# A change to a kernel

A Trainium2 kernel in raw Bass. Each change is traced through the code before it is run; then its result is given, and at the end why.

## The inputs

From the reference program:

~~~python
kernel_name = 'mk_hybrid_d1_jaxref_r8_39ab5f'
~~~

The reference program's inputs, by name, type and shape:

~~~text
L0_attn_a_content: float32 [4, 1024, 128]
L0_attn_a_Wq: float32 [128, 128]
L0_attn_a_Wk: float32 [128, 128]
L0_attn_a_Wv: float32 [128, 128]
L0_attn_b_w_qkv: float32 [384, 128]
L0_attn_b_w_out: float32 [128, 128]
L0_attn_b_b_out: float32 [128]
L0_ffn_router_w: float32 [128, 8]
L0_ffn_expert_bias: float32 [8]
L0_ffn_w1: float32 [8, 128, 128]
L0_ffn_w2: float32 [8, 128, 128]
L0_ffn_w3: float32 [8, 128, 128]
L0_ffn_sw1: float32 [128, 128]
L0_ffn_sw2: float32 [128, 128]
L0_ffn_sw3: float32 [128, 128]
~~~

## The kernel

This version passes the check below. Parts that the changes do not touch are left out, as marked.

~~~python
from contextlib import ExitStack
import numpy as np
import concourse.bass as bass
from concourse import mybir
F32 = mybir.dt.float32
BF16 = mybir.dt.bfloat16
ALU = mybir.AluOpType
ACT = mybir.ActivationFunctionType
AX = mybir.AxisListType
P = 128
B = 4
S = 1024
D = 128
HD = 8
NG = 4
GH = 4
GR = GH * HD
NT = S // P
# ... lines 19 to 24 stand in the diff
PARTS = 3
PR = 32
MAXROW = PARTS * PR
VW = (HD + 1) * GH
EPS = 1e-5
SCALE = float(HD) ** -0.5
DMA = 16
class Buffers:
    pass
def allocate(nc, ctx):
    m = Buffers()
    def sb(name, shape, dt=F32):
        return ctx.enter_context(nc.sbuf_tensor(name, shape, dt))
    m.x = sb("x", [P, TILES * D])
    m.attn = sb("attn", [P, TILES * D])
    m.ident = sb("ident", [P, P])
    m.w_q = sb("w_q", [P, 2, 2, D])
    m.w_v = sb("w_v", [P, D])
    m.w_out = sb("w_out", [P, D])
    m.b_out = sb("b_out", [P, D])
    m.rope = m.attn[:, 0:2 * S].rearrange("p (k s) -> p k s", k=2)
    m.w_router = sb("w_router", [P, E])
    m.e_bias = sb("e_bias", [P, E])
    m.w1 = sb("w1", [P, NE, D])
    m.w2 = sb("w2", [P, NE, D])
    m.w3 = sb("w3", [P, NE, D])
    m.gates = sb("gates", [P, TILES, NE])
# ... lines 52 to 60 stand in the diff
    m.room = m.probs[:, :, :, :].rearrange("p a h s -> p (a h s)")
    m.vg = sb("vg", [P, NG, NT, VW])
    m.causal = sb("causal", [P, P])
    m.w01 = sb("w01", [P, HD + 1])
    m.ps_one = ctx.enter_context(nc.psum_tensor("ps_one", [P, 2, CHUNK], F32))
    m.ps_two = ctx.enter_context(nc.psum_tensor("ps_two", [P, 2, 2 * CHUNK], F32))
    m.ps_sum = ctx.enter_context(nc.psum_tensor("ps_sum", [P, 2, CHUNK], F32))
    m.q_parts = nc.dram_tensor("q_parts", (B, PARTS, P, S), BF16, kind="Internal").ap()
    m.k_parts = nc.dram_tensor("k_parts", (B, PARTS, P, S), BF16, kind="Internal").ap()
    m.v_rows = nc.dram_tensor("v_rows", (B, NG, NT, P, GR), F32, kind="Internal").ap()
    return m
def tile_cols(tile):
    return bass.ds(tile * D, D)
def chunk_cols(chunk):
    return bass.ds(chunk * CHUNK, CHUNK)
# ... lines 76 to 107 stand in the diff
            pool.memset(m.expo[:, :], -0.5)
            pool.memset(m.vg[:, :, :, GR:VW], 1.0)
            pool.memset(m.gates[:, :, E:NE], 1.0)
            pool.wait_ge(cleared, 3)
            pool.affine_select(out=m.causal[:, :], in_=m.causal[:, :], compare_op=ALU.is_ge, fill=0.0,
                               base=0, pattern=[[1, P]], channel_multiplier=-1)
            pool.affine_select(out=m.ident[:, :], in_=m.ident[:, :], compare_op=ALU.not_equal, fill=1.0,
                               base=0, pattern=[[-1, P]], channel_multiplier=1)
# ... lines 116 to 125 stand in the diff
        return ctx.enter_context(nc.semaphore(f"{tag}_{name}"))
# ... lines 127 to 132 stand in the diff
    s.turned = sem("turned")
    s.xt_done = sem("xt_done")
# ... lines 135 to 299 stand in the diff
        def sem(name):
# ... lines 301 to 307 stand in the diff
        max_loaded = sem("max_loaded")
        t_filled = sem("t_filled")
        exp_done = sem("exp_done")
# ... lines 311 to 314 left out
        passed = sem("passed")
        passed_dve = sem("passed_dve")
# ... lines 317 to 324 left out
        block = ctx.enter_context(nc.Block())
# ... lines 326 to 346 left out
        def over_groups(eng, body):
            body(0, 0, n_groups, True)
            with eng.Fori(0, B - 1) as b:
                for g in range(1, NG):
                    body(b, g, NG, False)
                body(b + 1, 0, NG, False)
            for g in range(1, NG):
# ... lines 354 to 371 stand in the diff
                    sp.dma_start(m.qx[MAXROW + c:MAXROW + c + 1, g, :, :].rearrange("p h (t q) -> p (h t) q", q=P),
                                 mparts[:, c, :]).then_inc(max_loaded, DMA)
            def body(b, g, n_left, first):
                n = b * NG + g
# ... lines 376 to 386 stand in the diff
        def _(pool):
            def split_max(n, count, first=False):
                hold(pool, two_read, count, passed)
# ... lines 390 to 393 left out
                pool.tensor_tensor(left[:, :], turned_max[:, :], mparts[:, 0, :], ALU.subtract).then_inc(split, 1)
# ... lines 395 to 397 left out
                pool.tensor_tensor(mparts[:, 2, :], left[:, :], mparts[:, 1, :], ALU.subtract).then_inc(split, 1)
            def body(b, g, n_left, first):
                n = b * NG + g
                for jj, j in enumerate(order):
                    if masked_after:
                        pool.wait_ge(exp_done, (n * STEPS + jj * GH + GH) * 2)
                        if not (first and jj < 2):
                            pool.wait_ge(pv_done, n * STEPS + 4 * (jj - 1))
                        pool.tensor_tensor(pdiag[:, jj % 2, :, :], m.probs[:, jj % 4, :, j * P:(j + 1) * P],
                                           m.causal[:, :].unsqueeze(1).to_broadcast([P, GH, P]),
                                           ALU.mult).then_inc(masked, 1)
                    if jj == 5 and n_left >= 2:
                        done = min(STEPS - NT + 2, scores_beside(n_left)) + (0 if first else 1) + 1
                        split_max(n + 1, uses_before(n, n_left, first) + done)
# ... lines 412 to 414 left out
        def _(act):
            def copy_sums(n, half):
                act.wait_ge(pv_done, (n + 1) * STEPS - 2 * (1 - half))
                act.activation(sums[:, half * CHUNK:(half + 1) * CHUNK], m.ps_sum[:, half, :],
                               ACT.Copy).then_inc(o_copied, 1)
            def body(b, g, n_left, first):
                n = b * NG + g
                for jj in range(NT):
                    if not (first and jj < 4):
                        act.wait_ge(pv_done, n * STEPS + 4 * (jj - 3))
                    for hh in range(GH):
                        for half in range(2):
                            act.wait_ge(t_filled, (n * STEPS + jj * GH + hh) * 2 + half + 1)
                            act.activation(m.probs[:, jj % 4, hh, half * CHUNK:(half + 1) * CHUNK],
                                           m.ps_one[:, half, :], ACT.Exp, scale=SCALE).then_inc(exp_done, 1)
                        if not first and (jj, hh) in ((0, 2), (1, 0)):
                            copy_sums(n - 1, jj)
            over_groups(act, body)
            for half in range(2):
                copy_sums(n_groups - 1, half)
        @block.vector
        def _(dve):
# ... lines 437 to 461 left out
            def body(b, g, n_left, first):
                n = b * NG + g
                for k, (_, kind, v) in enumerate(uses(n_left, first)):
                    count, slot = uses_before(n, n_left, first) + k, (slot_of(g, first) + k) % 2
                    if kind == "score":
                        ahead, hh, i = score_step(v)
                        take_max((g + ahead) % 2, hh, i, slot, count)
                    elif kind == "sums":
                        finish(n - 1, *((b, g - 1) if g else (b - 1, NG - 1)), slot, count)
                    else:
                        copy_max(slot, count, n + 1)
# ... lines 473 to 480 left out
        def _(pe):
# ... lines 482 to 501 left out
            def weigh(n, g, jj, quarter, first):
# ... lines 503 to 519 left out
                for k, (kind, q0, q1) in enumerate(pieces):
                    rows = HD if kind == "diagonal" else HD + 1
                    for hh in range(GH):
                        w = m.w01[:, :] if kind == "ones" else m.vg[:, g, j, hh:hh + GH * (rows - 1) + 1:GH]
                        src = pdiag[:, jj % 2, hh, :] if kind == "diagonal" else m.probs[:, jj % 4, hh, q0:q1]
                        last = pe.matmul(m.ps_sum[32 * hh:32 * hh + rows, half, q0 - half * CHUNK:q1 - half * CHUNK],
                                         w, src, start=jj == 0 and quarter % 2 == 0 and k == 0,
                                         stop=jj == NT - 1 and k == len(pieces) - 1, skip_group_check=True)
                last.then_inc(pv_done, 1)
            def body(b, g, n_left, first):
# ... lines 530 to 540 left out
                for step in range(STEPS):
                    jj, hh = divmod(step, GH)
                    exponents(jj, hh, 0)
                    while k < len(todo) and todo[k][0] == step:
                        _, kind, v = todo[k]
                        count, slot = uses_before(n, n_left, first) + k, (slot_of(g, first) + k) % 2
                        if kind == "score":
                            ahead, sh, i = score_step(v)
                            sg = (g + ahead) % NG
                            if sh == 0 and i == 0:
                                pe.wait_ge(group_loaded[sg], DMA * LOADS * (b + (g + ahead) // NG + 1))
# ... lines 552 to 563 left out
            for v in range(STEPS + NT):
                if v % STEPS == 0:
                    pe.wait_ge(group_loaded[v // STEPS], DMA * LOADS)
# ... lines 567 to 572 left out
            for quarter in range(4):
                weigh(n_groups - 1, NG - 1, NT - 1, quarter, False)
            turn_sums(n_groups - 1, uses_in_all % 2, uses_in_all)
# ... lines 576 to 620 stand in the diff
        s = norm_semaphores(nc, ctx, f"{layer}r")
        kept = sem("kept")
        scored, taken = sem("scored"), sem("taken")
        step, exped, ranked = sem("step"), sem("exped"), sem("ranked")
        room = m.room[:, B * S:]
        def scratch(n):
            return room[:, n * TILES * E:(n + 1) * TILES * E].rearrange("p (t e) -> p t e", e=E)
        logits, prob, sel, eq, rank, hot, sel2, hot2 = (scratch(n) for n in range(8))
        small = room[:, 8 * TILES * E:8 * TILES * E + 4 * TILES].rearrange("p (k t) -> p k t", k=4)
# ... lines 630 to 673 stand in the diff
            def chain(ins):
# ... lines 675 to 681 stand in the diff
            chain(dve.tensor_reduce(small[:, 1, :], prob, AX.X, ALU.add))
            chain(dve.reciprocal(small[:, 1, :], small[:, 1, :]))
            chain(dve.tensor_tensor(prob, prob, wide(1), ALU.mult))
            bias = m.e_bias[:, :].unsqueeze(1).to_broadcast([P, TILES, E])
            chain(dve.tensor_tensor(sel, prob, bias, ALU.add))
            dve.wait_ge(ranked, E)
# ... lines 688 to 697 left out
def experts(nc, m, xt_all, layer, out):
    last_layer = out is not None
    with ExitStack() as ctx:
        def sem(name):
            return ctx.enter_context(nc.semaphore(f"{layer}e_{name}"))
        h_done = sem("h_done")
        s_done = sem("s_done")
        a_done = sem("a_done")
        y_done = sem("y_done")
        acc_done = sem("acc_done")
# ... lines 708 to 713 stand in the diff
        silu = room[:, 0:1024].rearrange("p (k n) -> p k n", k=2)
        hid = room[:, 1024:2048].rearrange("p (k n) -> p k n", k=2)
        acc = room[:, 2048:3072].rearrange("p (k n) -> p k n", k=2)
        gate = room[:, 3072:3072 + 2 * CT * NE].rearrange("p (k t e) -> p k t e", k=2, t=CT)
        block = ctx.enter_context(nc.Block())
        gates_flat = m.gates[:, :, :].rearrange("p t e -> p (t e)")
        @block.tensor
        def _(pe):
# ... lines 722 to 727 left out
            def output(b, k):
                e = k % NE
                pe.wait_ge(a_done, b * (2 * NE) + k + 1)
                if k >= 2:
                    pe.wait_ge(acc_done, (b * (2 * NE) + k - 1) * CT)
                for t in range(CT):
                    last = pe.matmul(m.ps_one[:, k % 2, t * D:(t + 1) * D], hid[:, k % 2, t * P:(t + 1) * P],
                                     m.w2[:, e, :], start=True, stop=True, skip_group_check=True)
                last.then_inc(y_done, 1)
            with pe.Fori(0, B) as b:
# ... lines 738 to 742 left out
                pe.wait_ge(acc_done, (b + 1) * (2 * NE * CT))
        @block.scalar
        def _(act):
            with act.Fori(0, B) as b:
                for k in range(2 * NE):
                    act.wait_ge(h_done, b * (2 * NE) + k + 1)
                    act.activation(silu[:, k % 2, :], m.ps_two[:, k % 2, 0:CHUNK], ACT.Silu).then_inc(s_done, 1)
        @block.vector
        def _(dve):
            def begin(b, h):
# ... lines 753 to 755 left out
                dve.tensor_copy(acc[:, h, :], m.x[:, chunk_cols(chunk)]).then_inc(begun, 1)
                dve.tensor_copy(gate[:, h, :, :].rearrange("p t e -> p (t e)"),
                                gates_flat[:, bass.ds(chunk * (CT * NE), CT * NE)]).then_inc(begun, 1)
            def gather(b, k):
# ... lines 760 to 766 left out
                for t in range(CT):
                    part = acc[:, h, t * D:(t + 1) * D]
                    dve.scalar_tensor_tensor(part, m.ps_one[:, k % 2, t * D:(t + 1) * D], gate[:, h, t, e:e + 1],
                                             part, ALU.mult, ALU.add).then_inc(acc_done, 1)
                if e == NE - 1:
# ... lines 772 to 777 stand in the diff
                        begin(b, k // NE)
                    dve.wait_ge(s_done, b * (2 * NE) + k + 1)
                    dve.tensor_tensor(hid[:, k % 2, :], silu[:, k % 2, :], m.ps_two[:, k % 2, CHUNK:2 * CHUNK],
                                      ALU.mult).then_inc(a_done, 1)
# ... lines 782 to 784 left out
        if last_layer:
            @block.sync
            def _(sp):
                sp.sem_inc(acc_free, 2)
                rows = out.rearrange("b (h t p) d -> p b h t d", p=P, t=CT)
                with sp.Fori(0, B) as b:
                    for h in range(2):
                        sp.wait_ge(acc_done, (b * (2 * NE) + (h + 1) * NE) * CT)
                        sp.dma_start(rows[:, bass.ds(b, 1), h, :, :].rearrange("p b t d -> p (b t) d"),
                                     acc[:, h, :].rearrange("p (t d) -> p t d", t=CT)).then_inc(stored[h], DMA)
                        sp.wait_ge(stored[h], DMA * (b + 1))
                        sp.sem_inc(acc_free, 1)
def build(nc, a, out):
# ... lines 798 to 814 stand in the diff
def _layout(i):
    perm = np.arange(D).reshape(NG, GH, HD).transpose(0, 2, 1).reshape(-1)
    swap = np.roll(np.arange(D).reshape(NG, GH, HD), HD // 2, axis=2).transpose(0, 2, 1).reshape(-1)
# ... lines 818 to 829 left out
def _rope_tables():
    half = HD // 2
# ... lines 832 to 834 left out
    rows = np.stack([np.concatenate([cos, cos]), np.concatenate([-sin, sin])])
    rows = np.broadcast_to(rows[:, None, :, None, :], (2, NG, 2 * half, GH, S)).reshape(2, P, S)
# ... lines 837 to 848 left out
~~~

## The check

Each version is built for the chip and then run in the instruction-level simulator with its race detector on. The run must end, and the outputs must be finite and agree with the reference within bounds. A version can fail by a data race, a semaphore race, a deadlock, NaN or inf, wrong values, a read of memory that it has not written, or a refusal by the build. The simulator fills memory that was never written with NaN and refuses most reads of bytes that still belong to an earlier tile.

## Change 1, to the kernel above

~~~diff
--- before.py
+++ after.py
@@ -19,6 +19,7 @@
 TILES = B * NT
 CHUNK = 512
 CT = CHUNK // P
+CHUNKS = B * S // CHUNK
 HALVES = S // CHUNK
 E = 8
 NE = E + 1
@@ -52,9 +53,10 @@
     m.xn = sb("xn", [P, 2, CHUNK])
     m.xt = sb("xt", [P, 2, CHUNK])
     m.stats = sb("stats", [P, 2, CT, 6])
-    m.mv = sb("mv", [P, 2, CT, 2])
-    m.rstd = sb("rstd", [P, 2, CT])
-    m.expo = sb("expo", [P, CT])
+    m.mv_chunk = sb("mv_chunk", [P, 2, CT * 2])
+    m.mv = sb("mv", [P, TILES * 2])
+    m.rstd = sb("rstd", [P, TILES])
+    m.expo = sb("expo", [P, TILES])
     m.qx = sb("qx", [P, NG, GH, S], BF16)
     m.kx = sb("kx", [P, NG, GH, S], BF16)
     m.probs = sb("probs", [P, 4, GH, S])
@@ -76,32 +78,52 @@
 def hold(eng, sem, value, passed):
     eng.wait_ge(sem, value)
     eng.sem_inc(passed, 1)
+def over_chunks(eng, body, lead=0, start=0):
+    pairs = (CHUNKS - lead - start) // 2
+    def run(t, low, high):
+        body(t, low, lambda k: low + k >= 0 and high + k < CHUNKS)
+    for t in range(-lead, start):
+        run(t, t, t)
+    with eng.Fori(0, pairs) as i:
+        for h in range(2):
+            run(i * 2 + (start + h), start + h, start + h + 2 * pairs - 2)
+    for t in range(start + 2 * pairs, CHUNKS):
+        run(t, t, t)
+def moments(dve, m, s, chunk, low):
+    h = low % 2
+    if low > 0:
+        hold(dve, s.stats_kept, chunk, s.passed_dve)
+    for t in range(CT):
+        dve.bn_stats(m.stats[:, h, t, :], m.x[:, tile_cols(chunk * CT + t)]).then_inc(s.moments, 1)
+    hold(dve, s.moments, chunk * CT + CT, s.passed_dve)
+    for t in range(CT):
+        dve.bn_aggr(m.mv_chunk[:, h, t * 2:t * 2 + 2], m.stats[:, h, t, :]).then_inc(s.stats_done, 1)
+    hold(dve, s.stats_done, chunk * CT + CT, s.passed_dve)
+    dve.tensor_copy(m.mv[:, bass.ds(chunk * (CT * 2), CT * 2)], m.mv_chunk[:, h, :]).then_inc(s.stats_kept, 1)
 def setup(nc, m, a):
     with ExitStack() as ctx:
+        x_loaded = [ctx.enter_context(nc.semaphore(f"x_loaded{b}")) for b in range(B)]
         loaded = ctx.enter_context(nc.semaphore("loaded"))
         cleared = ctx.enter_context(nc.semaphore("cleared"))
         zeroed = ctx.enter_context(nc.semaphore("zeroed"))
+        s = norm_semaphores(nc, ctx, "s")
         block = ctx.enter_context(nc.Block())
         loads = [
-            (m.x[:, :].rearrange("p (t d) -> p t d", d=D), a["x"].rearrange("b (t p) d -> p (b t) d", p=P)),
             (m.w_q[:, 0, 0, :], a["a_wq"]),
             (m.w_q[:, 1, 0, :], a["a_wk"]),
             (m.w_v[:, :], a["a_wv"]),
-            (m.w_out[:, :], a["b_wout"]),
-            (m.b_out[:, :], a["b_bias"].partition_broadcast(P)),
-            (m.w_router[:, :], a["router"]),
-            (m.e_bias[:, :], a["e_bias"].partition_broadcast(P)),
         ]
-        for w, routed, shared in ((m.w1, "w1", "sw1"), (m.w3, "w3", "sw3"), (m.w2, "w2", "sw2")):
-            loads.append((w[:, 0:E, :], a[routed].rearrange("e i o -> i e o")))
-            loads.append((w[:, E, :], a[shared]))
         @block.sync
         def _(sp):
+            for b in range(B):
+                sp.dma_start(m.x[:, b * NT * D:(b + 1) * NT * D].rearrange("p (t d) -> p t d", d=D),
+                             a["x"][b, :, :].rearrange("(t p) d -> p t d", p=P)).then_inc(x_loaded[b], DMA)
             for out, src in loads:
                 sp.dma_start(out, src).then_inc(loaded, DMA)
             sp.wait_ge(loaded, DMA * len(loads))
         @block.gpsimd
         def _(pool):
+            pool.memset(m.kx[:, :, :, :].bitcast(F32), 0.0).then_inc(zeroed, 1)
             pool.memset(m.ident[:, :], 0.0).then_inc(cleared, 1)
             pool.memset(m.w01[:, :], 0.0).then_inc(cleared, 1)
             pool.memset(m.causal[:, :], 1.0).then_inc(cleared, 1)
@@ -116,10 +138,12 @@
             pool.memset(m.w01[:, HD:HD + 1], 1.0)
         @block.vector
         def _(dve):
-            dve.memset(m.qx[:, :, :, :], 0.0).then_inc(zeroed, 1)
-            dve.memset(m.kx[:, :, :, :], 0.0).then_inc(zeroed, 1)
+            dve.memset(m.qx[:, :, :, :].bitcast(F32), 0.0)
             dve.memset(m.ps_sum[:, :, :], 0.0)
-            dve.wait_ge(zeroed, 2)
+            for chunk in range(CHUNKS):
+                dve.wait_ge(x_loaded[chunk // HALVES], DMA)
+                moments(dve, m, s, chunk, chunk)
+            dve.wait_ge(zeroed, 1)
             dve.memset(m.kx[MAXROW:MAXROW + PARTS, :, :, :], 1.0)
 def norm_semaphores(nc, ctx, tag):
     def sem(name):
@@ -127,6 +151,7 @@
     s = Buffers()
     s.moments = sem("moments")
     s.stats_done = sem("stats_done")
+    s.stats_kept = sem("stats_kept")
     s.shifted = sem("shifted")
     s.rstd_done = sem("rstd_done")
     s.xn_done = sem("xn_done")
@@ -135,165 +160,200 @@
     s.passed_dve = sem("passed_dve")
     s.passed_pool = sem("passed_pool")
     return s
-def norm_dve_moments(nc, dve, m, s, chunk, h):
+def norm_pool_rstd(pool, m, s):
+    pool.tensor_scalar(m.rstd[:, :], m.mv[:, 1:2 * TILES:2], EPS, 0.0, ALU.add, ALU.add).then_inc(s.shifted, 1)
+    pool.wait_ge(s.shifted, 1)
+    pool.tensor_tensor(m.rstd[:, :], m.rstd[:, :], m.expo[:, :], ALU.pow).then_inc(s.rstd_done, 1)
+def norm_dve_apply(dve, m, s, chunk, low):
+    if low <= 0:
+        dve.wait_ge(s.rstd_done, 1)
+    if low >= 2:
+        dve.wait_ge(s.turned, chunk - 1)
     for t in range(CT):
-        dve.bn_stats(m.stats[:, h, t, :], m.x[:, tile_cols(chunk * CT + t)]).then_inc(s.moments, 1)
-    hold(dve, s.moments, chunk * CT + CT, s.passed_dve)
-    for t in range(CT):
-        dve.bn_aggr(m.mv[:, h, t, :], m.stats[:, h, t, :]).then_inc(s.stats_done, 1)
-def norm_pool_rstd(nc, pool, m, s, chunk, h):
-    hold(pool, s.stats_done, chunk * CT + CT, s.passed_pool)
-    pool.tensor_scalar(m.rstd[:, h, :], m.mv[:, h, :, 1], EPS, 0.0, ALU.add, ALU.add).then_inc(s.shifted, 1)
-    pool.wait_ge(s.shifted, chunk + 1)
-    pool.tensor_tensor(m.rstd[:, h, :], m.rstd[:, h, :], m.expo[:, :], ALU.pow).then_inc(s.rstd_done, 1)
-def norm_dve_apply(nc, dve, m, s, chunk, h):
-    dve.wait_ge(s.stats_done, chunk * CT + CT)
-    dve.wait_ge(s.rstd_done, chunk + 1)
-    for t in range(CT):
-        dve.tensor_scalar(m.xn[:, h, t * P:(t + 1) * P], m.x[:, tile_cols(chunk * CT + t)],
-                          m.mv[:, h, t, 0:1], m.rstd[:, h, t:t + 1],
+        tile = chunk * CT + t
+        dve.tensor_scalar(m.xn[:, low % 2, t * P:(t + 1) * P], m.x[:, tile_cols(tile)],
+                          m.mv[:, bass.ds(tile * 2, 1)], m.rstd[:, bass.ds(tile, 1)],
                           ALU.subtract, ALU.mult).then_inc(s.xn_done, 1)
-def norm_pe_turn(nc, pe, m, s, chunk, h):
+def norm_pe_turn(pe, m, s, chunk, low):
+    h = low % 2
     pe.wait_ge(s.xn_done, chunk * CT + CT)
+    if low >= 2:
+        pe.wait_ge(s.xt_done, chunk - 1)
     for t in range(CT):
         last = pe.transpose(m.ps_one[:, h, t * P:(t + 1) * P], m.xn[:, h, t * P:(t + 1) * P], m.ident[:, :])
     last.then_inc(s.turned, 1)
-def over_chunks(eng, body):
-    with eng.Fori(0, B - 1) as b:
-        for h in range(2):
-            body(b * 2 + h, h, True)
-    for h in range(2):
-        body(2 * (B - 1) + h, h, h == 0)
-def project(nc, m, layer, weights):
+LOADS = 2 * PARTS * PARTS + 1
+def load_group(sp, m, b, g, group_loaded):
+    for p in range(PARTS):
+        for c in range(PARTS):
+            r = p * PR + c * HD
+            for dst, src, part in ((m.qx, m.q_parts, p), (m.kx, m.k_parts, c)):
+                rows = src[bass.ds(b, 1), part, g * GR:(g + 1) * GR, :]
+                sp.dma_start(dst[r:r + HD, g, :, :].rearrange("p h s -> p (h s)"),
+                             rows.rearrange("b (d h) s -> (b d) (h s)", h=GH)).then_inc(group_loaded[g], DMA)
+    sp.dma_start(m.vg[:, g, :, 0:GR],
+                 m.v_rows[bass.ds(b, 1), g, :, :, :].rearrange("b t p r -> p (b t) r")
+                 ).then_inc(group_loaded[g], DMA)
+def project(nc, m, layer, weights, later, group_loaded):
     rope = layer == "b"
     with ExitStack() as ctx:
         def sem(name):
             return ctx.enter_context(nc.semaphore(f"{layer}p_{name}"))
         s = norm_semaphores(nc, ctx, f"{layer}p")
         w_loaded = sem("w_loaded")
+        later_loaded = sem("later_loaded")
         qk_done = sem("qk_done")
         v_done = sem("v_done")
         v_copied = sem("v_copied")
-        turned_q = sem("turned_q")
+        product = sem("product")
         rotated = sem("rotated")
         high = sem("high")
         rest1 = sem("rest1")
         middle = sem("middle")
-        low = sem("low")
+        low_done = sem("low_done")
         stored = [sem(f"stored{h}") for h in range(2)]
         staging_free = sem("staging_free")
         room = m.room
-        rest = room[:, 0:1024]
-        prod_c, prod_s = room[:, 1024:2048], room[:, 2048:3072]
-        full = room[:, 3072:4096]
-        vbuf = room[:, 4096:5120].rearrange("p (h n) -> p h n", h=2)
-        pbuf = room[:, 5120:8192].bitcast(BF16).rearrange("p (h c n) -> p h c n", h=2, c=PARTS)
-        qk = m.ps_two[:, 0, :]
-        qk_swapped = m.ps_two[:, 1, :]
+        prod = room[:, 0:4096].rearrange("p (h k n) -> p h k n", h=2, k=2)
+        rest = room[:, 4096:6144].rearrange("p (h n) -> p h n", h=2)
+        vbuf = room[:, 6144:7168].rearrange("p (h n) -> p h n", h=2)
+        pbuf = room[:, 7168:10240].bitcast(BF16).rearrange("p (h c n) -> p h c n", h=2, c=PARTS)
+        USES = 2 if rope else 1
+        def source(h):
+            return prod[:, h, 0, :] if rope else m.ps_two[:, h, :]
         block = ctx.enter_context(nc.Block())
         @block.sync
         def _(sp):
             for out, src in weights:
                 sp.dma_start(out, src).then_inc(w_loaded, DMA)
+            for out, src in later:
+                sp.dma_start(out, src).then_inc(later_loaded, DMA)
             sp.sem_inc(staging_free, 2)
-            def body(b, h):
+            def store(b, h):
                 chunk = b * 2 + h
-                sp.wait_ge(low, chunk + 1)
-                sp.wait_ge(middle, chunk + 1)
-                for c in range(PARTS):
-                    for i, dst in enumerate((m.q_parts, m.k_parts)):
-                        out = dst[bass.ds(b, 1), c, :, h * CHUNK:(h + 1) * CHUNK].rearrange("b p n -> (b p) n")
-                        sp.dma_start(out, pbuf[:, h, c, i * CHUNK:(i + 1) * CHUNK]).then_inc(stored[h], DMA)
                 sp.wait_ge(v_copied, chunk + 1)
                 for t in range(CT):
                     out = m.v_rows[bass.ds(b, 1), :, h * CT + t, :, :].rearrange("b g p r -> p (b g) r")
                     sp.dma_start(out, vbuf[:, h, t * D:(t + 1) * D].rearrange("p (g r) -> p g r", g=NG)
                                  ).then_inc(stored[h], DMA)
+                for c, part_done in enumerate((high, middle, low_done)):
+                    sp.wait_ge(part_done, chunk + 1)
+                    for i, dst in enumerate((m.q_parts, m.k_parts)):
+                        out = dst[bass.ds(b, 1), c, :, h * CHUNK:(h + 1) * CHUNK].rearrange("b p n -> (b p) n")
+                        sp.dma_start(out, pbuf[:, h, c, i * CHUNK:(i + 1) * CHUNK]).then_inc(stored[h], DMA)
+            def release(b, h):
                 sp.wait_ge(stored[h], (b + 1) * (DMA * (2 * PARTS + CT)))
                 sp.sem_inc(staging_free, 1)
-            with sp.Fori(0, B) as b:
-                for h in range(2):
-                    body(b, h)
+            def pair(b, first=False):
+                store(b, 0)
+                if not first:
+                    release(b - 1, 1)
+                store(b, 1)
+                release(b, 0)
+            pair(0, first=True)
+            pair(1)
+            for g in range(3):
+                load_group(sp, m, 0, g, group_loaded)
+            with sp.Fori(0, B - 2) as b:
+                pair(b + 2)
+            release(B - 1, 1)
+            if later:
+                sp.wait_ge(later_loaded, DMA * len(later))
         @block.gpsimd
         def _(pool):
-            norm_pool_rstd(nc, pool, m, s, 0, 0)
-            def body(chunk, h, more):
-                if more:
-                    norm_pool_rstd(nc, pool, m, s, chunk + 1, 1 - h)
-                if rope:
-                    pool.wait_ge(turned_q, chunk * 2 + 2)
-                    pool.tensor_tensor(full, prod_c, prod_s, ALU.add).then_inc(rotated, 1)
-            over_chunks(pool, body)
+            norm_pool_rstd(pool, m, s)
+            def body(t, low, has):
+                if rope and has(2):
+                    chunk, h = t + 2, low % 2
+                    pool.wait_ge(product, chunk * 2 + 2)
+                    pool.tensor_tensor(prod[:, h, 0, :], prod[:, h, 0, :], prod[:, h, 1, :], ALU.add
+                                       ).then_inc(rotated, 1)
+                if has(0):
+                    h = low % 2
+                    pool.wait_ge(middle, t + 1)
+                    pool.tensor_tensor(pbuf[:, h, 2, :], rest[:, h, :], pbuf[:, h, 1, :], ALU.subtract
+                                       ).then_inc(low_done, 1)
+            over_chunks(pool, body, lead=2)
         @block.vector
         def _(dve):
-            norm_dve_moments(nc, dve, m, s, 0, 0)
-            norm_dve_apply(nc, dve, m, s, 0, 0)
-            def body(chunk, h, more):
-                if more:
-                    norm_dve_moments(nc, dve, m, s, chunk + 1, 1 - h)
-                dve.wait_ge(qk_done, chunk + 1)
-                source = qk
-                if rope:
-                    for n, (ps, out) in enumerate(((qk, prod_c), (qk_swapped, prod_s))):
-                        table = m.rope[:, n, h * CHUNK:(h + 1) * CHUNK].unsqueeze(1).to_broadcast([P, 2, CHUNK])
-                        dve.tensor_tensor(out.rearrange("p (i n) -> p i n", i=2),
-                                          ps.rearrange("p (i n) -> p i n", i=2), table,
-                                          ALU.mult).then_inc(turned_q, 1)
-                    source = full
-                if more:
-                    norm_dve_apply(nc, dve, m, s, chunk + 1, 1 - h)
-                dve.wait_ge(high, chunk + 1)
-                dve.tensor_tensor(rest, source, pbuf[:, h, 0, :], ALU.subtract).then_inc(rest1, 1)
-                dve.wait_ge(middle, chunk + 1)
-                dve.wait_ge(rest1, chunk + 1)
-                dve.tensor_tensor(pbuf[:, h, 2, :], rest, pbuf[:, h, 1, :], ALU.subtract).then_inc(low, 1)
-                dve.wait_ge(low, chunk + 1)
-            over_chunks(dve, body)
+            def body(t, low, has):
+                if has(3):
+                    norm_dve_apply(dve, m, s, t + 3, low + 3)
+                if rope and has(1):
+                    chunk, h = t + 1, (low + 1) % 2
+                    if low + 1 <= 0:
+                        dve.wait_ge(w_loaded, DMA * len(weights))
+                    if low + 1 >= 2:
+                        dve.wait_ge(rest1, chunk - 1)
+                    for n in range(2):
+                        dve.wait_ge(qk_done, chunk * 2 + n + 1)
+                        half = low + 1 & 1
+                        table = m.rope[:, n, half * CHUNK:(half + 1) * CHUNK].unsqueeze(1).to_broadcast([P, 2, CHUNK])
+                        dve.tensor_tensor(prod[:, h, n, :].rearrange("p (i n) -> p i n", i=2),
+                                          m.ps_two[:, n, :].rearrange("p (i n) -> p i n", i=2), table,
+                                          ALU.mult).then_inc(product, 1)
+                if has(0):
+                    h = low % 2
+                    dve.wait_ge(high, t + 1)
+                    if low >= 2:
+                        dve.wait_ge(low_done, t - 1)
+                    dve.tensor_tensor(rest[:, h, :], source(h), pbuf[:, h, 0, :], ALU.subtract).then_inc(rest1, 1)
+            over_chunks(dve, body, lead=3, start=2)
         @block.scalar
         def _(act):
-            def body(chunk, h, more):
-                act.wait_ge(s.turned, chunk + 1)
-                act.activation(m.xt[:, h, :], m.ps_one[:, h, :], ACT.Copy).then_inc(s.xt_done, 1)
-                act.wait_ge(staging_free, chunk + 1)
-                if rope:
-                    act.wait_ge(rotated, chunk + 1)
-                else:
-                    act.wait_ge(qk_done, chunk + 1)
-                act.activation(pbuf[:, h, 0, :], full if rope else qk, ACT.Copy).then_inc(high, 1)
-                act.wait_ge(v_done, chunk + 1)
-                act.activation(vbuf[:, h, :], m.ps_sum[:, h, :], ACT.Copy).then_inc(v_copied, 1)
-                act.wait_ge(rest1, chunk + 1)
-                act.activation(pbuf[:, h, 1, :], rest, ACT.Copy).then_inc(middle, 1)
-            over_chunks(act, body)
+            def body(t, low, has):
+                if has(3):
+                    h = (low + 3) % 2
+                    act.wait_ge(s.turned, t + 4)
+                    act.activation(m.xt[:, h, :], m.ps_one[:, h, :], ACT.Copy).then_inc(s.xt_done, 1)
+                if has(1):
+                    chunk, h = t + 1, (low + 1) % 2
+                    act.wait_ge(staging_free, chunk + 1)
+                    act.wait_ge(v_done, chunk + 1)
+                    act.activation(vbuf[:, h, :], m.ps_sum[:, h, :], ACT.Copy).then_inc(v_copied, 1)
+                    if rope:
+                        act.wait_ge(rotated, chunk + 1)
+                    else:
+                        act.wait_ge(qk_done, chunk + 1)
+                    act.activation(pbuf[:, h, 0, :], source(h), ACT.Copy).then_inc(high, 1)
+                if has(0):
+                    h = low % 2
+                    act.wait_ge(rest1, t + 1)
+                    act.activation(pbuf[:, h, 1, :], rest[:, h, :], ACT.Copy).then_inc(middle, 1)
+            over_chunks(act, body, lead=3)
         @block.tensor
         def _(pe):
-            pe.wait_ge(w_loaded, DMA * len(weights)) if weights else None
-            def body(chunk, h, more, first=False):
-                norm_pe_turn(nc, pe, m, s, chunk, h)
-                pe.wait_ge(s.xt_done, chunk + 1)
-                for t in range(CT):
-                    last = pe.matmul(m.ps_sum[:, h, t * D:(t + 1) * D], m.xt[:, h, t * P:(t + 1) * P],
-                                     m.w_v[:, :], start=True, stop=True, skip_group_check=True)
-                last.then_inc(v_done, 1)
-                if not first:
-                    pe.wait_ge(turned_q if rope else rest1, chunk * 2 if rope else chunk)
-                for swapped in range(2 if rope else 1):
-                    for i in range(2):
-                        last = pe.matmul(m.ps_two[:, swapped, i * CHUNK:(i + 1) * CHUNK],
-                                         m.w_q[:, i, swapped, :], m.xt[:, h, :], start=True, stop=True)
-                last.then_inc(qk_done, 1)
-            body(0, 0, True, first=True)
-            with pe.Fori(0, B - 1) as b:
-                body(b * 2 + 1, 1, True)
-                body(b * 2 + 2, 0, True)
-            body(2 * B - 1, 1, False)
-def attend(nc, m, layer):
+            def body(t, low, has):
+                if has(1):
+                    norm_pe_turn(pe, m, s, t + 1, low + 1)
+                if has(0):
+                    h = low % 2
+                    if weights and low <= 0:
+                        pe.wait_ge(w_loaded, DMA * len(weights))
+                    pe.wait_ge(s.xt_done, t + 1)
+                    for n in range(USES):
+                        slot = n if rope else h
+                        if rope and low >= 1:
+                            pe.wait_ge(product, t * 2 + n - 1)
+                        if not rope and low >= 2:
+                            pe.wait_ge(rest1, t - 1)
+                        for i in range(2):
+                            last = pe.matmul(m.ps_two[:, slot, i * CHUNK:(i + 1) * CHUNK],
+                                             m.w_q[:, i, n, :], m.xt[:, h, :], start=True, stop=True)
+                        last.then_inc(qk_done, 1)
+                    if low >= 2:
+                        pe.wait_ge(v_copied, t - 1)
+                    for k in range(CT):
+                        last = pe.matmul(m.ps_sum[:, h, k * D:(k + 1) * D], m.xt[:, h, k * P:(k + 1) * P],
+                                         m.w_v[:, :], start=True, stop=True, skip_group_check=True)
+                    last.then_inc(v_done, 1)
+            over_chunks(pe, body, lead=1, start=2)
+def attend(nc, m, layer, group_loaded):
     masked_after = layer == "a"
     n_groups = B * NG
     order = list(range(NT - 1, -1, -1))
     STEPS = NT * GH
     QUARTER = S // 4
-    LOADS = 2 * PARTS * PARTS + 1
     USES = STEPS + 2
     AHEAD = STEPS + 1 + NT
     with ExitStack() as ctx:
@@ -301,7 +361,6 @@
             return ctx.enter_context(nc.semaphore(f"{layer}t_{name}"))
         def sb(name, shape, dt=F32):
             return ctx.enter_context(nc.sbuf_tensor(f"{layer}t_{name}", shape, dt))
-        group_loaded = [sem(f"group_loaded{g}") for g in range(NG)]
         two_filled = sem("two_filled")
         two_read = sem("two_read")
         split = sem("split")
@@ -354,18 +413,6 @@
                 body(B - 1, g, NG - g, False)
         @block.sync
         def _(sp):
-            def load(b, g):
-                for p in range(PARTS):
-                    for c in range(PARTS):
-                        r = p * PR + c * HD
-                        for dst, src, part in ((m.qx, m.q_parts, p), (m.kx, m.k_parts, c)):
-                            rows = src[bass.ds(b, 1), part, g * GR:(g + 1) * GR, :]
-                            sp.dma_start(dst[r:r + HD, g, :, :].rearrange("p h s -> p (h s)"),
-                                         rows.rearrange("b (d h) s -> (b d) (h s)", h=GH)
-                                         ).then_inc(group_loaded[g], DMA)
-                sp.dma_start(m.vg[:, g, :, 0:GR],
-                             m.v_rows[bass.ds(b, 1), g, :, :, :].rearrange("b t p r -> p (b t) r")
-                             ).then_inc(group_loaded[g], DMA)
             def maxima(n, g):
                 sp.wait_ge(split, 4 * n + 4)
                 for c in range(PARTS):
@@ -376,11 +423,9 @@
                 if n_left >= 4:
                     if not first:
                         sp.wait_ge(pv_done, STEPS * n)
-                    load(b + (g + 3) // NG, (g + 3) % NG)
+                    load_group(sp, m, b + (g + 3) // NG, (g + 3) % NG, group_loaded)
                 if n_left >= 2:
                     maxima(n + 1, (g + 1) % NG)
-            for g in range(3):
-                load(0, g)
             maxima(0, 0)
             over_groups(sp, body)
         @block.gpsimd
@@ -576,45 +621,73 @@
 def project_out(nc, m):
     with ExitStack() as ctx:
         def sem(name):
-            return ctx.enter_context(nc.semaphore(f"out_{name}"))
-        copied, turned, at_done = sem("copied"), sem("turned"), sem("at_done")
-        mixed, biased, added = sem("mixed"), sem("biased"), sem("added")
+            return ctx.enter_context(nc.semaphore(f"o_{name}"))
+        s = norm_semaphores(nc, ctx, "on")
+        copied = sem("copied")
+        turned = sem("turned")
+        at_done = sem("at_done")
+        mixed = sem("mixed")
+        biased = sem("biased")
+        added = sem("added")
+        mix = m.room[:, 0:2 * CHUNK].rearrange("p (h n) -> p h n", h=2)
         block = ctx.enter_context(nc.Block())
+        @block.scalar
+        def _(act):
+            def body(t, low, has):
+                if has(2):
+                    if low + 2 >= 2:
+                        act.wait_ge(turned, t + 1)
+                    act.activation(m.xn[:, low % 2, :], m.attn[:, chunk_cols(t + 2)], ACT.Copy).then_inc(copied, 1)
+                if has(1):
+                    h = (low + 1) % 2
+                    act.wait_ge(turned, t + 2)
+                    act.activation(m.xt[:, h, :], m.ps_one[:, h, :], ACT.Copy).then_inc(at_done, 1)
+            over_chunks(act, body, lead=2)
+        @block.tensor
+        def _(pe):
+            def body(t, low, has):
+                if has(1):
+                    h = (low + 1) % 2
+                    pe.wait_ge(copied, t + 2)
+                    for k in range(CT):
+                        last = pe.transpose(m.ps_one[:, h, k * P:(k + 1) * P], m.xn[:, h, k * P:(k + 1) * P],
+                                            m.ident[:, :])
+                    last.then_inc(turned, 1)
+                if has(0):
+                    h = low % 2
+                    pe.wait_ge(at_done, t + 1)
+                    if low >= 2:
+                        pe.wait_ge(biased, t - 1)
+                    for k in range(CT):
+                        last = pe.matmul(m.ps_two[:, h, k * D:(k + 1) * D], m.xt[:, h, k * P:(k + 1) * P],
+                                         m.w_out[:, :], start=True, stop=True, skip_group_check=True)
+                    last.then_inc(mixed, 1)
+            over_chunks(pe, body, lead=1, start=2)
+        @block.gpsimd
+        def _(pool):
+            def body(t, low, has):
+                x = m.x[:, chunk_cols(t)]
+                hold(pool, biased, t + 1, s.passed_pool)
+                pool.tensor_tensor(x, x, mix[:, low % 2, :], ALU.add).then_inc(added, 1)
+            over_chunks(pool, body)
         @block.vector
         def _(dve):
-            dve.tensor_copy(m.xn[:, 0, :], m.attn[:, chunk_cols(0)]).then_inc(copied, 1)
-            def body(chunk, h, more):
-                if more:
-                    dve.tensor_copy(m.xn[:, 1 - h, :], m.attn[:, chunk_cols(chunk + 1)]).then_inc(copied, 1)
-                dve.wait_ge(mixed, chunk + 1)
-                bias = m.b_out[:, :].unsqueeze(1).to_broadcast([P, CT, D])
-                out = m.ps_two[:, h, 0:CHUNK].rearrange("p (t d) -> p t d", t=CT)
-                mix = m.probs[:, 0, h, 0:CHUNK]
-                dve.tensor_tensor(mix.rearrange("p (t d) -> p t d", t=CT), out, bias, ALU.add).then_inc(biased, 1)
-                dve.wait_ge(biased, chunk + 1)
-                x = m.x[:, chunk_cols(chunk)]
-                dve.tensor_tensor(x, x, mix, ALU.add).then_inc(added, 1)
-            over_chunks(dve, body)
-        @block.scalar
-        def _(act):
-            def body(chunk, h, more):
-                act.wait_ge(turned, chunk + 1)
-                act.activation(m.xt[:, h, :], m.ps_one[:, h, :], ACT.Copy).then_inc(at_done, 1)
-            over_chunks(act, body)
-        @block.tensor
-        def _(pe):
-            def body(chunk, h, more):
-                pe.wait_ge(copied, chunk + 1)
-                for t in range(CT):
-                    last = pe.transpose(m.ps_one[:, h, t * P:(t + 1) * P], m.xn[:, h, t * P:(t + 1) * P], m.ident[:, :])
-                last.then_inc(turned, 1)
-                pe.wait_ge(at_done, chunk + 1)
-                for t in range(CT):
-                    last = pe.matmul(m.ps_two[:, h, t * D:(t + 1) * D], m.xt[:, h, t * P:(t + 1) * P], m.w_out[:, :],
-                                     start=True, stop=True, skip_group_check=True)
-                last.then_inc(mixed, 1)
-            over_chunks(pe, body)
+            def body(t, low, has):
+                if has(2):
+                    h = low % 2
+                    dve.wait_ge(mixed, t + 3)
+                    if low >= 0:
+                        dve.wait_ge(added, t + 1)
+                    bias = m.b_out[:, :].unsqueeze(1).to_broadcast([P, CT, D])
+                    dve.tensor_tensor(mix[:, h, :].rearrange("p (t d) -> p t d", t=CT),
+                                      m.ps_two[:, h, 0:CHUNK].rearrange("p (t d) -> p t d", t=CT),
+                                      bias, ALU.add).then_inc(biased, 1)
+                if has(0):
+                    hold(dve, added, t + 1, s.passed_dve)
+                    moments(dve, m, s, t, low)
+            over_chunks(dve, body, lead=2)
 def route(nc, m, xt_all, layer):
+    with_moments = layer == "a"
     with ExitStack() as ctx:
         def sem(name):
             return ctx.enter_context(nc.semaphore(f"{layer}r_{name}"))
@@ -630,44 +703,53 @@
         block = ctx.enter_context(nc.Block())
         @block.gpsimd
         def _(pool):
+            if with_moments:
+                pool.wait_ge(s.stats_kept, CHUNKS)
+            norm_pool_rstd(pool, m, s)
             for e in range(E):
                 pool.memset(rank[:, :, e:e + 1], float(E - e)).then_inc(ranked, 1)
-            norm_pool_rstd(nc, pool, m, s, 0, 0)
-            def body(chunk, h, more):
-                if more:
-                    norm_pool_rstd(nc, pool, m, s, chunk + 1, 1 - h)
-            over_chunks(pool, body)
         @block.scalar
         def _(act):
-            def body(chunk, h, more):
-                act.wait_ge(s.turned, chunk + 1)
+            def body(t, low, has):
+                h = low % 2
+                act.wait_ge(s.turned, t + 1)
+                if low >= 2:
+                    act.wait_ge(scored, t - 1)
                 act.activation(m.xt[:, h, :], m.ps_one[:, h, :], ACT.Copy).then_inc(s.xt_done, 1)
-                act.activation(xt_all[:, chunk_cols(chunk)], m.ps_one[:, h, :], ACT.Copy).then_inc(kept, 1)
-            over_chunks(act, body)
+                act.activation(xt_all[:, chunk_cols(t)], m.ps_one[:, h, :], ACT.Copy).then_inc(kept, 1)
+            over_chunks(act, body, start=2)
             act.wait_ge(step, 2)
             act.activation(prob, prob, ACT.Exp).then_inc(exped, 1)
         @block.tensor
         def _(pe):
-            def body(chunk, h, more):
-                norm_pe_turn(nc, pe, m, s, chunk, h)
-                pe.wait_ge(s.xt_done, chunk + 1)
-                for t in range(CT):
-                    last = pe.matmul(m.ps_sum[:, h, t * E:(t + 1) * E], m.xt[:, h, t * P:(t + 1) * P],
-                                     m.w_router[:, :], start=True, stop=True, skip_group_check=True)
-                last.then_inc(scored, 1)
-            over_chunks(pe, body)
+            def body(t, low, has):
+                if has(1):
+                    if low + 1 >= 2:
+                        pe.wait_ge(kept, t)
+                    norm_pe_turn(pe, m, s, t + 1, low + 1)
+                if has(0):
+                    h = low % 2
+                    pe.wait_ge(s.xt_done, t + 1)
+                    if low >= 2:
+                        pe.wait_ge(taken, t - 1)
+                    for k in range(CT):
+                        last = pe.matmul(m.ps_sum[:, h, k * E:(k + 1) * E], m.xt[:, h, k * P:(k + 1) * P],
+                                         m.w_router[:, :], start=True, stop=True, skip_group_check=True)
+                    last.then_inc(scored, 1)
+            over_chunks(pe, body, lead=1, start=2)
         @block.vector
         def _(dve):
-            norm_dve_moments(nc, dve, m, s, 0, 0)
-            norm_dve_apply(nc, dve, m, s, 0, 0)
             flat = room[:, 0:TILES * E]
-            def body(chunk, h, more):
-                if more:
-                    norm_dve_moments(nc, dve, m, s, chunk + 1, 1 - h)
-                    norm_dve_apply(nc, dve, m, s, chunk + 1, 1 - h)
-                dve.wait_ge(scored, chunk + 1)
-                dve.tensor_copy(flat[:, bass.ds(chunk * (CT * E), CT * E)], m.ps_sum[:, h, 0:CT * E]).then_inc(taken, 1)
-            over_chunks(dve, body)
+            if with_moments:
+                over_chunks(dve, lambda t, low, has: moments(dve, m, s, t, low), start=2)
+            def body(t, low, has):
+                if has(2):
+                    norm_dve_apply(dve, m, s, t + 2, low + 2)
+                if has(0):
+                    dve.wait_ge(scored, t + 1)
+                    dve.tensor_copy(flat[:, bass.ds(t * (CT * E), CT * E)], m.ps_sum[:, low % 2, 0:CT * E]
+                                    ).then_inc(taken, 1)
+            over_chunks(dve, body, lead=2)
             def wide(k):
                 return small[:, k, :].unsqueeze(2).to_broadcast([P, TILES, E])
             done = [0]
@@ -675,7 +757,7 @@
                 done[0] += 1
                 ins.then_inc(step, 1)
                 dve.wait_ge(step, done[0])
-            dve.wait_ge(taken, 2 * B)
+            dve.wait_ge(taken, CHUNKS)
             chain(dve.tensor_reduce(small[:, 0, :], logits, AX.X, ALU.max))
             chain(dve.tensor_tensor(prob, logits, wide(0), ALU.subtract))
             dve.wait_ge(exped, 1)
@@ -708,6 +790,7 @@
         begun = sem("begun")
         passed = sem("passed")
         put = sem("put")
+        s = norm_semaphores(nc, ctx, f"{layer}e")
         stored = [sem(f"stored{h}") for h in range(2)]
         acc_free = sem("acc_free")
         room = m.room[:, 2 * B * S:]
@@ -772,6 +855,8 @@
                     hold(dve, acc_done, before + CT, passed)
                     if not last_layer:
                         dve.tensor_copy(m.x[:, chunk_cols(b * 2 + h)], acc[:, h, :]).then_inc(put, 1)
+                        dve.wait_ge(put, b * 2 + h + 1)
+                        moments(dve, m, s, b * 2 + h, h)
             with dve.Fori(0, B) as b:
                 for k in range(2 * NE):
                     if k % NE == 0:
@@ -798,17 +883,25 @@
     with ExitStack() as ctx:
         m = allocate(nc, ctx)
         xt_all = m.room[:, 0:B * S]
+        group_loaded = {layer: [ctx.enter_context(nc.semaphore(f"{layer}_group_loaded{g}")) for g in range(NG)]
+                        for layer in "ab"}
+        expert_loads = [
+            (m.w_out[:, :], a["b_wout"]), (m.b_out[:, :], a["b_bias"].partition_broadcast(P)),
+            (m.w_router[:, :], a["router"]), (m.e_bias[:, :], a["e_bias"].partition_broadcast(P)),
+        ]
+        for w, routed, shared in ((m.w1, "w1", "sw1"), (m.w3, "w3", "sw3"), (m.w2, "w2", "sw2")):
+            expert_loads += [(w[:, 0:E, :], a[routed].rearrange("e i o -> i e o")), (w[:, E, :], a[shared])]
         setup(nc, m, a)
-        project(nc, m, "a", [])
-        attend(nc, m, "a")
+        project(nc, m, "a", [], expert_loads, group_loaded["a"])
+        attend(nc, m, "a", group_loaded["a"])
         route(nc, m, xt_all, "a")
         experts(nc, m, xt_all, "a", None)
         project(nc, m, "b", [
             (m.w_q[:, 0, 0, :], a["b_wq"]), (m.w_q[:, 1, 0, :], a["b_wk"]),
             (m.w_q[:, 0, 1, :], a["b_wq_swapped"]), (m.w_q[:, 1, 1, :], a["b_wk_swapped"]),
             (m.w_v[:, :], a["b_wv"]), (m.rope, a["rope"]),
-        ])
-        attend(nc, m, "b")
+        ], [], group_loaded["b"])
+        attend(nc, m, "b", group_loaded["b"])
         project_out(nc, m)
         route(nc, m, xt_all, "b")
         experts(nc, m, xt_all, "b", out)
~~~

### Trace

1. Inventory, in diff order.
- `CHUNKS = 8`. `mv`, `rstd` and `expo` grow to `TILES`, and `mv_chunk` is new.
- `over_chunks(lead, start)` becomes a skewed software pipeline, and `moments` becomes a shared helper with `stats_kept`.
- `setup`: four x loads on `x_loaded[b]`, weight loads moved out, bitcast memsets of `qx`/`kx` (`kx` on gpsimd), moments on vector.
- `norm_pool_rstd` runs once for all tiles. Apply and turn gain explicit waits.
- `load_group` becomes global, and `group_loaded` is made in `build`.
- `project`: new room layout (`prod`, `rest`, `vbuf`, `pbuf`), new order on all engines, low part moved to gpsimd, stores split per part with a delayed `release`, and a prefetch of groups 0..2.
- `attend` drops its first three loads.
- `project_out` and `route` are pipelined, and `experts` adds moments after `put`.

2. `over_chunks` by hand.
- `lead=3, start=0`: pairs = 5//2 = 2; static t = -3..-1, loop t = 0..3 (low 0,1; high 2,3), static 4..7.
- `lead=3, start=2`: pairs = 1; static -3..1, loop 2,3, static 4..7.
- `lead=1, start=2`: static -1..1, loop 2..5, static 6,7.
- `lead=2, start=0`: static -2,-1, loop 0..5, static 6,7.
- `has(3)` in the first case reaches 6 < 8 in the loop. Every chunk is covered once, with the right parity.

3. Setup. Does vector write `kx[96:99]` before gpsimd zeroes it? `dve.wait_ge(zeroed, 1)` follows `pool.memset(m.kx...).then_inc(zeroed, 1)`, so they are ordered. Bitcasting BF16 `[.., 1024]` to F32 gives whole words of zero. Each chunk's bn_stats waits `x_loaded[chunk // HALVES]` at 16, the full DMA count on its own semaphore.

4. `moments` reuse. `bn_aggr` of chunk c rewrites `mv_chunk[:, h]`, last read by the copy of chunk c-2. When low is odd or ≥2, the hold requires `stats_kept >= chunk`. When low is 0 in a loop (chunk 2b), the preceding odd chunk already held `stats_kept >= 2b-1`, which covers the copy of chunk 2b-2. `stats[:, h]` was read by aggregates that the `stats_done` hold waited for.

5. `project`, PE and PSUM. Turn c writes `ps_one[:, c%2]` after `xt_done >= c-1`, so the copy of c-2 is done. With rope, the chunk t matmul into slot n waits `product >= 2t+n-1`, exactly the previous chunk's product n. `ps_sum[:, h]` waits `v_copied >= t-1`. Without rope, slot h waits `rest1 >= t-1`, and `rest` follows `high`, so both readers are finished. No bank is shared at one time.

6. `project`, first trips for layer "a" (no rope) on scalar, body order `has(3)`, `has(1)`, `has(0)`:
- t=-3, -2: xt 0 and xt 1. They need turned 1 and 2, which PE gives at t=-1 and t=0.
- t=-1: xt 2; chunk 0: `staging_free >= 1`, v copy, high becomes 1.
- t=0: xt 3; chunk 1: `staging_free >= 2`, v copy, high becomes 2; then middle for chunk 0 after `rest1 >= 1`, so middle = 1.
- t=1: xt 4; then chunk 2: `act.wait_ge(staging_free, chunk + 1)`, needing 3. Only after that comes `has(0)`, the middle of chunk 1.

7. Who raises `staging_free` to 3? Sync starts with `sp.sem_inc(staging_free, 2)`. Every further increment is in `release`. `pair(0, first=True)` executes `store(0, 0)`, skips the release of b-1, executes `store(0, 1)`, and only then `release(0, 0)`.
- `store(0, 0)` needs v_copied 1, high 1, middle 1 and low_done 1. The first three hold after scalar t=0, and gpsimd t=0 gives low_done 1 once middle is 1. It passes.
- `store(0, 1)` has chunk = 1. It needs v_copied 2 and high 2, both given at scalar t=0, and then `sp.wait_ge(part_done, chunk + 1)` with `middle >= 2`.
- The increment that makes middle 2 is scalar's t=1 `has(0)`, behind scalar's own wait for `staging_free >= 3`.

8. Is there another source for either value? `middle` is incremented only by the scalar activation in `has(0)`, one per chunk. At t=-1, -2 and -3 `has(0)` is false since `low + 0 >= 0` fails, so it gives nothing early. `staging_free` is incremented only by the initial 2 and by `release`. Scalar executes its stream in order (the Trainium skill's TensorE page gives ScalarE a strict FIFO queue) and the sync waits are in program order. The cycle is scalar → `staging_free` 3 → sync `release(0, 0)` → sync `store(0, 1)` → `middle` 2 → scalar t=1 `has(0)`. It closes on every schedule.

9. Can scalar even reach t=1's `has(1)`? xt 4 needs turned 5 from PE t=3, after chunk 2's matmuls with `rest1 >= 1` (vector t=0) and `v_copied >= 1`; both hold. Vector's apply of chunk 4 at t=1 needs turned 3, given. So scalar arrives at the blocked wait. Had it stalled sooner, the run would still be stopped.

10. Remaining places. The prefetch `load_group(sp, m, 0, g, ...)` sits after `pair(1)`, which includes `release(0, 1)`, so batch 0 is fully stored by then; it is never reached. `room` ends at 10240 of 16384 columns. `experts` waits `put` before reading `m.x` for moments. `project_out`: vector's rewrite of `mix` chunk t+2 waits `added >= t+1`; scalar rewrites `xn` after `turned >= t+1`, which frees chunk t. In `route`, `ps_one` is guarded by `kept` and `xt` by `scored`. New SBUF is a few hundred bytes, and new operands are SBUF for gpsimd and one PSUM input for vector.

11. Weighing. Data ordering traced clean in every block examined. The circular wait between `staging_free` and `middle` in the first `project` block is independent of timing and occurs before any output exists. The forecast is a deadlock.

Verdict before the run: it deadlocks (chance of passing: 3 in 100).

### Result

The version deadlocked.

~~~text
DeadlockException: Deadlock detected!
simulate(): machine quiescent with 30 timeline(s) still parked — deadlock:
  Core 0: ACT waits for SP, SP waits for ACT.
  The program has branches, so an instruction said to be still to come may never run.
  Core 0: ACT is stuck at I-604 (EventSemaphore, just before kernel.py:313): ap_staging_free (Sem148) is 2 and must be >= 3. SP I-264 (EventSemaphore, just before kernel.py:237) would add 1, but comes 4 instructions after I-258, where SP is stuck; 5 more instructions would add to it.
  Core 0: SP is stuck at I-258 (DMACopy, kernel.py:243): ap_middle (Sem144) is 1 and must be >= 2. ACT I-596 (Activation, kernel.py:322) adds 1 on each pass of its loop, and ACT
~~~

## Trying a fix

Steps 7 and 8 found this: ACT I-604, with `ap_staging_free` 2 and 3 needed, is the `has(1)` wait at t=1. SP I-258, with `ap_middle` 1 and 2 needed, is in `store(0, 1)`. `middle` must precede the staging wait; the message is cut after ACT.

~~~diff
--- before.py
+++ after.py
@@ -307,4 +307,8 @@
                     act.wait_ge(s.turned, t + 4)
                     act.activation(m.xt[:, h, :], m.ps_one[:, h, :], ACT.Copy).then_inc(s.xt_done, 1)
+                if has(0):
+                    h = low % 2
+                    act.wait_ge(rest1, t + 1)
+                    act.activation(pbuf[:, h, 1, :], rest[:, h, :], ACT.Copy).then_inc(middle, 1)
                 if has(1):
                     chunk, h = t + 1, (low + 1) % 2
@@ -317,8 +321,4 @@
                         act.wait_ge(qk_done, chunk + 1)
                     act.activation(pbuf[:, h, 0, :], source(h), ACT.Copy).then_inc(high, 1)
-                if has(0):
-                    h = low % 2
-                    act.wait_ge(rest1, t + 1)
-                    act.activation(pbuf[:, h, 1, :], rest[:, h, :], ACT.Copy).then_inc(middle, 1)
             over_chunks(act, body, lead=3)
         @block.tensor
~~~

At body t, `middle` for chunk t needs only `rest1` from `high` of the previous body. Sync can then finish `store` of chunk t and release chunk t-1, which the staging wait needs. The two activations use different `pbuf` halves, and no count changes. With rope, gpsimd's `rotated` for chunk t+2 needs no later staging. The risk is a second fault in the pipelined blocks that never ran, such as a race in `route` or `experts`. Chance of passing: 77 in 100.

The patched version stopped with an error in the simulator.

~~~text
RuntimeError: Attempt to update semaphore #115 br_ranked but uncleared and last updated by s_moments
~~~

### A second try, on top of the first

The first fault is gone: the run now reaches `route` of layer "b", and a fault it hid shows. `br_ranked` got semaphore 115, which `s_moments` had raised in `setup` and nothing cleared. Counting from the first message's `ap_middle` 144 and `ap_staging_free` 148, `setup` held 108 to 124 and `project` began at 125. Freed numbers seem to be handed out only once the fresh ones end at 255. With likely 12 names per `attend`, `route` "b" runs out after six of its 16, leaving 31 requests too many counting 21 in `experts`. Change 1 added ten-name `norm_semaphores` calls to `setup`, `project_out` and both `experts`, most names unused there. The repair allocates only the family each block uses, saving 40; merely renaming or reordering would leave the shortage.

~~~diff
--- before.py
+++ after.py
@@ -107,5 +107,5 @@
         cleared = ctx.enter_context(nc.semaphore("cleared"))
         zeroed = ctx.enter_context(nc.semaphore("zeroed"))
-        s = norm_semaphores(nc, ctx, "s")
+        s = norm_semaphores(nc, ctx, "s", norm=False)
         block = ctx.enter_context(nc.Block())
         loads = [
@@ -146,18 +146,20 @@
             dve.wait_ge(zeroed, 1)
             dve.memset(m.kx[MAXROW:MAXROW + PARTS, :, :, :], 1.0)
-def norm_semaphores(nc, ctx, tag):
+def norm_semaphores(nc, ctx, tag, stats=True, norm=True):
     def sem(name):
         return ctx.enter_context(nc.semaphore(f"{tag}_{name}"))
     s = Buffers()
-    s.moments = sem("moments")
-    s.stats_done = sem("stats_done")
-    s.stats_kept = sem("stats_kept")
-    s.shifted = sem("shifted")
-    s.rstd_done = sem("rstd_done")
-    s.xn_done = sem("xn_done")
-    s.turned = sem("turned")
-    s.xt_done = sem("xt_done")
-    s.passed_dve = sem("passed_dve")
-    s.passed_pool = sem("passed_pool")
+    if stats:
+        s.moments = sem("moments")
+        s.stats_done = sem("stats_done")
+        s.stats_kept = sem("stats_kept")
+        s.passed_dve = sem("passed_dve")
+        s.passed_pool = sem("passed_pool")
+    if norm:
+        s.shifted = sem("shifted")
+        s.rstd_done = sem("rstd_done")
+        s.xn_done = sem("xn_done")
+        s.turned = sem("turned")
+        s.xt_done = sem("xt_done")
     return s
 def norm_pool_rstd(pool, m, s):
@@ -200,5 +202,5 @@
         def sem(name):
             return ctx.enter_context(nc.semaphore(f"{layer}p_{name}"))
-        s = norm_semaphores(nc, ctx, f"{layer}p")
+        s = norm_semaphores(nc, ctx, f"{layer}p", stats=False)
         w_loaded = sem("w_loaded")
         later_loaded = sem("later_loaded")
@@ -623,5 +625,5 @@
         def sem(name):
             return ctx.enter_context(nc.semaphore(f"o_{name}"))
-        s = norm_semaphores(nc, ctx, "on")
+        s = norm_semaphores(nc, ctx, "on", norm=False)
         copied = sem("copied")
         turned = sem("turned")
@@ -692,5 +694,5 @@
         def sem(name):
             return ctx.enter_context(nc.semaphore(f"{layer}r_{name}"))
-        s = norm_semaphores(nc, ctx, f"{layer}r")
+        s = norm_semaphores(nc, ctx, f"{layer}r", stats=with_moments)
         kept = sem("kept")
         scored, taken = sem("scored"), sem("taken")
@@ -791,5 +793,5 @@
         passed = sem("passed")
         put = sem("put")
-        s = norm_semaphores(nc, ctx, f"{layer}e")
+        s = norm_semaphores(nc, ctx, f"{layer}e", stats=not last_layer, norm=False)
         stored = [sem(f"stored{h}") for h in range(2)]
         acc_free = sem("acc_free")
~~~

From 108 on, the blocks now ask for 12, 19, 12, 16, 16, 19, 12, 11, 11 and 11 semaphores, 139 in all, ending at 246, so none is reused. No wait or increment changes. The count rests on `attend` likely using 12 and on no left-out line reading a dropped name. The last `route` and `experts` have not run to their end, but they largely repeat layer "a" code. Chance of passing: 88 in 100.

The patched version passed the check.

The pass confirms the new ACT order and that the semaphores now suffice; the patched version was not run on a chip. Both faults are cured. ACT gives up copying chunk t+1 before waiting `rest1`; the delayed `release` stays. `attend`'s 12 names and the allocation order are guesses. "most names unused there" is false of `project_out`, which uses five of ten. Forecast 1's "needs only `rest1`" omits `act.wait_ge(s.turned, t + 4)`. `passed_pool` still lies unused in `setup`.

## Why change 1 failed

The rule comes from the code: in-order streams and a credit held behind its own consumer. Before the change, `body` in SP's stream raised `staging_free` at the end of each chunk, and ACT raised `middle` for a chunk before it asked credit for the next. A chip would hang as well (not run): the Trainium skill's page on debugging hangs lists unsatisfiable semaphore waits as a cause.

The runs showed a second fault. A semaphore that still holds a non-zero count may be updated under a new name only when that old count has been cleared. `setup` raises `s.moments` CT times for each of 8 chunks, so it ends at 32. Under the new name, vector's `dve.wait_ge(ranked, E)` needs 8 and would be satisfied before gpsimd wrote `rank`. Before the change `setup` had no `norm_semaphores` call and neither had `project_out` or `experts`, so the kernel asked for far fewer names. The repair has to keep the names within the supply or clear a count before its reuse.

The trace in hindsight. The forecast was right. Step 7 decided it by running SP's `store(0, 1)` against ACT's t=1 trip, and step 8 closed the cycle by listing every increment of `middle` and `staging_free`. The first result settles step 9's doubt: ACT does reach the wait for 3. The findings of step 10 on `project_out`, `route` and `experts` lay beyond that stop; the patched version ran through these blocks and passed. The trace totalled SBUF but never semaphores, and there the second fault lay.

To carry over. When a change software-pipelines an engine's loop and also delays the release of a two-slot staging buffer, run the first trips of both streams and check that each release needs no signal that the waiting engine gives only after that release. When it also adds semaphores in many blocks, total them over the whole kernel.
